# Attention terms for both edge ends computed in the node pass and gathered by source and destination, replacing the per-block destination projection

A Trainium2 kernel in raw Bass, reviewed for correctness before it was run.

## The reference

~~~python
import numpy as np
import jax
import jax.numpy as jnp
def _softmax(x, axis=-1):
    return jax.nn.softmax(x, axis=axis)
def _gelu(x):
    return jax.nn.gelu(x, approximate=True)
def _silu(x):
    return jax.nn.silu(x)
def _sigmoid(x):
    return jax.nn.sigmoid(x)
def _layernorm(x, axis=-1, eps=1e-05):
    m = jnp.mean(x, axis=axis, keepdims=True)
    v = jnp.var(x, axis=axis, keepdims=True)
    return (x - m) / jnp.sqrt(v + eps)
def _scatter_add(tgt, idx, src, axis=0):
    return tgt.at[idx].add(src)
def _segment_sum(src, seg, n):
    return jax.ops.segment_sum(src, seg, n)
kernel_name = 'mk_gnn_resnorm_d1_gnn_r32_aa9f8e'
def setup_inputs(seed: int=0):
    np.random.seed(seed)
    _w = jnp.asarray
    def _rec_inputs():
        import jax
        import jax.numpy as jnp
        _gk = jax.random.key(seed)
        x = -0.0001394 + 0.9999 * jax.random.normal(jax.random.fold_in(_gk, 1), (50000, 768), jnp.float32)
        src = jax.random.randint(jax.random.fold_in(_gk, 2), (25000,), 0, 50000, jnp.int32)
        dst = jnp.minimum((50000 * jax.random.uniform(jax.random.fold_in(_gk, 3), (25000,)) ** 2.0).astype(jnp.int32), 49999)
        _o = jnp.argsort(dst, stable=True)
        src = src[_o]
        dst = dst[_o]
        return (x, src, dst)
    x, src, dst = _rec_inputs()
    def _L0_gnn_setup():
        import jax, jax.numpy as jnp
        import numpy as np
        N = 50000
        E = 250000
        H = 12
        D = 64
        NEG_SLOPE = 0.2
        key = jax.random.key(seed)
        k1, k2, k3, k4, k5, k6, k7 = jax.random.split(key, 7)
        h = jax.random.normal(k1, (N, H * D), dtype=jnp.float32)
        src = jnp.concatenate([jnp.arange(N, dtype=jnp.int32), jax.random.randint(k2, (E - N,), 0, N, dtype=jnp.int32)])
        dst = jnp.concatenate([jnp.arange(N, dtype=jnp.int32), jax.random.randint(k3, (E - N,), 0, N, dtype=jnp.int32)])
        xav = 1.414 / np.sqrt(D)
        W_fc = jax.random.normal(k4, (D, D), dtype=jnp.float32) * xav
        attn_l = jax.random.normal(k5, (H, D), dtype=jnp.float32) * 0.15
        attn_r = jax.random.normal(k6, (H, D), dtype=jnp.float32) * 0.15
        W_res = jax.random.normal(k7, (D, D), dtype=jnp.float32) * xav
        return {'h': h, 'W_fc': W_fc, 'attn_l': attn_l, 'attn_r': attn_r, 'W_res': W_res, 'src': src, 'dst': dst}
    _L0_gnn_all = _L0_gnn_setup()
    _L0_gnn_in = {k: v for k, v in _L0_gnn_all.items() if k in ('W_fc', 'attn_l', 'attn_r', 'W_res')}
    del _L0_gnn_all
    return {'x': x, 'src': src, 'dst': dst, 'L0_gnn_W_fc': _L0_gnn_in['W_fc'], 'L0_gnn_attn_l': _L0_gnn_in['attn_l'], 'L0_gnn_attn_r': _L0_gnn_in['attn_r'], 'L0_gnn_W_res': _L0_gnn_in['W_res']}
def reference(x, src, dst, L0_gnn_W_fc, L0_gnn_attn_l, L0_gnn_attn_r, L0_gnn_W_res):
    import jax
    import jax.numpy as jnp
    def _L0_gnn_ref(h, W_fc, attn_l, attn_r, W_res, src, dst):
        import jax, jax.numpy as jnp
        import numpy as np
        N = 50000
        E = 250000
        H = 12
        D = 64
        NEG_SLOPE = 0.2
        n = h.shape[0]
        hh = h.reshape(n, H, D)
        ft = jnp.einsum('nhd,ed->nhe', hh, W_fc)
        a1 = jnp.einsum('nhd,hd->nh', ft, attn_l)
        a2 = jnp.einsum('nhd,hd->nh', ft, attn_r)
        e = jax.nn.leaky_relu(a1[src] + a2[dst], negative_slope=NEG_SLOPE)
        m = jax.ops.segment_max(e, dst, num_segments=n)
        ee = jnp.exp(e - m[dst])
        denom = jax.ops.segment_sum(ee, dst, num_segments=n)
        alpha = ee / denom[dst]
        agg = jax.ops.segment_sum(alpha[:, :, None] * ft[src], dst, num_segments=n)
        res = jnp.einsum('nhd,ed->nhe', hh, W_res)
        return jax.nn.relu((res + agg).reshape(n, H * D))
    x = _layernorm(x + _L0_gnn_ref(x, L0_gnn_W_fc, L0_gnn_attn_l, L0_gnn_attn_r, L0_gnn_W_res, src, dst), axis=-1)
    return x
_drawn_inputs = setup_inputs
def setup_inputs(seed=0):
    import zlib
    import numpy as np
    out = dict(_drawn_inputs(seed))
    spreads = {}
    factors = {}
    for name, (base, spread) in spreads.items():
        noise = np.random.default_rng([zlib.crc32(name.encode()), seed]).standard_normal(out[name].shape)
        drawn = base * np.exp(spread * noise) if base else spread * noise
        out[name] = jnp.asarray(drawn.astype(out[name].dtype))
    for name, factor in factors.items():
        out[name] = (out[name] * factor).astype(out[name].dtype)
    return out
~~~

## The kernel before

This version passed the check below.

Parts that the change does not touch are left out, as marked.

~~~python
from contextlib import ExitStack
import concourse.bass as bass
from concourse import mybir
H, D = 12, 64
F = H * D
P = 128
C = F // P
PAIR = 2 * D + 2
EPS = 1e-5
SLOPE = 0.2
BIG = 1 << 20
APART = 1.0e33
LOWEST = -2.0e38
def gnn_program(nc, x, W_fc, attn_l, attn_r, W_res, cols, rows, out, LEVELS):
    fp32, i32 = mybir.dt.float32, mybir.dt.int32
    ALU, ACT = mybir.AluOpType, mybir.ActivationFunctionType
    N = x.shape[0]
    G = 2 * P
    NG = -(-N // G)
    LAST0 = N - G
    FRESH = (NG - 1) * G - LAST0
    S = 6
    LAG = 6
    table = nc.dram_tensor("attention_terms", [N, H], fp32).ap()
    ctx = ExitStack()
    with ctx:
        def sb(name, shape, dt=fp32):
            return ctx.enter_context(nc.sbuf_tensor(name, shape, dt))
        def sem(name):
            return ctx.enter_context(nc.semaphore(name))
        def wait(eng, s, value):
            if not (isinstance(value, int) and value <= 0):
                eng.wait_ge(s, value)
        def hold(eng, s, value):
            if not (isinstance(value, int) and value <= 0):
                eng.wait_ge(s, value)
                eng.sem_inc(held, 1)
        psum = ctx.enter_context(nc.psum_tensor("psum", [P, 8 * 512], fp32))
        ident = sb("ident", [P, P])
        wtmp = sb("wtmp", [D, 3, D])
        attn_rows = sb("attn_rows", [H, 2, D])
        attn_cols = sb("attn_cols", [D, 2, H])
        w_node = sb("w_node", [P, C, PAIR])
        w_agg = sb("w_agg", [P, P])
        w_a2 = sb("w_a2", [P, C, 2])
        half = sb("half", [P, 1])
        zero1 = sb("zero1", [P, 1])
        held = sem("held")
        s_const, s_w, s_attn = sem("s_const"), sem("s_w"), sem("s_attn")
        s_attn_t, s_attn_c, s_wt, s_wset, s_u, s_uc = (sem(n) for n in
            ("s_attn_t", "s_attn_c", "s_wt", "s_wset", "s_u", "s_uc"))
        with nc.Block() as block:
            @block.sync
            def _(sp):
                for m, w in enumerate((W_fc, W_res, W_fc)):
                    sp.dma_start(wtmp[:, m, :], w).then_inc(s_w, 16)
                for m, a in enumerate((attn_l, attn_r)):
                    sp.dma_start(attn_rows[:, m, :], a).then_inc(s_attn, 16)
            @block.gpsimd
            def _(pool):
                nc.gpsimd.memset(ident[:], 0.0).then_inc(s_const, 1)
                nc.gpsimd.memset(half[:], -0.5).then_inc(s_const, 1)
                nc.gpsimd.memset(zero1[:], 0.0).then_inc(s_const, 1)
                nc.gpsimd.memset(w_node[:], 0.0).then_inc(s_const, 1)
                nc.gpsimd.memset(w_agg[:], 0.0).then_inc(s_const, 1)
                nc.gpsimd.memset(w_a2[:], 0.0).then_inc(s_const, 1)
                pool.wait_ge(s_const, 6)
                nc.gpsimd.affine_select(out=ident[:], in_=ident[:], compare_op=ALU.not_equal, fill=1.0, base=0,
                                        pattern=[[-1, P]], channel_multiplier=1).then_inc(s_const, 1)
            fc_res = psum[:, 0:D]
            res_fc = psum[:, 512:512 + D]
            aT = psum[0:D, 1024:1024 + 2 * H]
            ups = psum[:, 1536:1536 + 2 * H]
            @block.tensor
            def _(pe):
                pe.wait_ge(s_const, 7)
                pe.wait_ge(s_attn, 32)
                pe.wait_ge(s_w, 48)
                for m in range(2):
                    last = nc.tensor.transpose(aT[:, m * H:(m + 1) * H], attn_rows[:, m, :], ident[0:H, 0:H])
                last.then_inc(s_attn_t, 1)
                nc.tensor.transpose(fc_res, wtmp[:, 0:2, :].rearrange("e m d -> e (m d)"), ident[0:D, 0:D])
                nc.tensor.transpose(res_fc, wtmp[:, 1:3, :].rearrange("e m d -> e (m d)"), ident[0:D, 0:D]
                                    ).then_inc(s_wt, 1)
                pe.wait_ge(s_attn_c, 1)
                nc.tensor.matmul(ups[0:D, :], wtmp[0:D, 0, :], attn_cols[:, :, :].rearrange("p m h -> p (m h)"),
                                 start=True, stop=True)
                nc.tensor.matmul(ups[D:P, :], wtmp[0:D, 0, :], attn_cols[:, :, :].rearrange("p m h -> p (m h)"),
                                 start=True, stop=True).then_inc(s_u, 1)
            @block.vector
            def _(dve):
                dve.wait_ge(s_attn_t, 1)
                nc.vector.tensor_copy(attn_cols[:, :, :].rearrange("p m h -> p (m h)"), aT).then_inc(s_attn_c, 1)
                dve.wait_ge(s_wt, 1)
                dve.wait_ge(s_const, 7)
                nc.vector.tensor_copy(w_agg[0:D, 0:D], fc_res[0:D, :]).then_inc(s_wset, 1)
                nc.vector.tensor_copy(w_agg[D:P, D:P], res_fc[D:P, :]).then_inc(s_wset, 1)
                for c in range(C):
                    nc.vector.tensor_copy(w_node[0:D, c, 0:D], res_fc[0:D, :]).then_inc(s_wset, 1)
                    nc.vector.tensor_copy(w_node[D:P, c, D:2 * D], fc_res[D:P, :]).then_inc(s_wset, 1)
                dve.wait_ge(s_u, 1)
                for c in range(C):
                    for i in range(2):
                        part, h = slice(i * D, (i + 1) * D), 2 * c + i
                        nc.vector.tensor_copy(w_node[part, c, 2 * D + i:2 * D + i + 1], ups[part, h:h + 1]
                                              ).then_inc(s_uc, 1)
                        nc.vector.tensor_copy(w_a2[part, c, i:i + 1], ups[part, H + h:H + h + 1]).then_inc(s_uc, 1)
        with ExitStack() as phase:
            def buf(name, shape, dt=fp32):
                return phase.enter_context(nc.sbuf_tensor(name, shape, dt))
            xin = buf("xin", [P, S, 2, F])
            res = buf("res", [P, S, 2, F])
            terms = buf("terms", [P, S, 2, H])
            xT = buf("xT", [P, 2, F])
            junk = buf("junk", [P, 2, F])
            part = buf("part", [P, S, 2, 2])
            negmean = buf("negmean", [P, S, 2, 1])
            ssq = buf("ssq", [P, S, 2, 1])
            var = buf("var", [P, S, 2, 1])
            rstd = buf("rstd", [P, S, 2, 1])
            loaded = [sem(f"loaded{s}") for s in range(S)]
            stored = [sem(f"stored{s}") for s in range(S)]
            xT_ready, xT_copied, proj_ready, proj_used, terms_used = (sem(n) for n in
                ("xT_ready", "xT_copied", "proj_ready", "proj_used", "terms_used"))
# ... lines 125 to 143 left out
            def first_row(lap, s):
                return LAST0 if isinstance(lap, int) and S * lap + s == NG - 1 else lap * (S * G) + s * G
            def dram_rows(t, lap, s, n):
                return t[bass.ds(first_row(lap, s), G), :].rearrange("(p j) f -> p j f", j=2) if not isinstance(
                    lap, int) else t[first_row(lap, s):first_row(lap, s) + G, :].rearrange("(p j) f -> p j f", j=2)
            with nc.Block() as block:
                @block.sync
                def _(sp):
                    def store(lap, s):
                        is_last = isinstance(lap, int) and S * lap + s == NG - 1
                        p0 = FRESH // 2 if is_last else 0
                        hold(sp, out_ready, 2 * S * lap + 2 * s + 2)
                        sp.dma_start(dram_rows(out, lap, s, F)[p0:P], res[p0:P, s]).then_inc(stored[s], 16)
                        sp.dma_start(dram_rows(table, lap, s, H)[p0:P], terms[p0:P, s]).then_inc(stored[s], 16)
                    def step(lap, s):
                        hold(sp, proj_used, 2 * S * (lap - 1) + 2 * (s + 1))
                        sp.dma_start(xin[:, s], dram_rows(x, lap, s, F)).then_inc(loaded[s], 16)
                        if not isinstance(lap, int) or S * lap + s >= LAG:
                            store(lap - (LAG - s + S - 1) // S, (s - LAG) % S)
                    def flush():
                        for g in range(NG - LAG, NG):
                            store(g // S, g % S)
                        for i in range(S):
                            sp.wait_ge(stored[i], 32 * (-(-(NG - i) // S)))
                    laps(sp, step, flush)
                @block.tensor
                def _(pe):
                    def project(lap, s, j):
# ... lines 172 to 176 left out
                        for c in range(C):
                            last = nc.tensor.matmul(ps[:, c // 3, c % 3, :], xT[:, t % 2, c * P:(c + 1) * P],
                                                    w_node[:, c, :], start=True, stop=True)
                        last.then_inc(proj_ready, 1)
                    def step(lap, s):
                        for j in range(2):
# ... lines 183 to 186 left out
                            for c in range(C):
                                last = nc.tensor.transpose(xT_ps(t)[:, c * P:(c + 1) * P],
                                                           xin[:, s, j, c * P:(c + 1) * P], ident[:])
                            last.then_inc(xT_ready, 1)
                            if j:
                                project(lap, s, 0)
# ... lines 193 to 219 left out
                def _(dve):
                    def step(lap, s):
                        for j in range(2):
                            t = 2 * s + j
                            dve.wait_ge(proj_ready, 2 * S * lap + t + 1)
                            if j == 0:
                                wait(dve, stored[s], 32 * lap)
                            ps = proj_ps(t)
                            nc.vector.tensor_copy(terms[:, s, j, :].rearrange("p (b c w) -> p b c w", b=2, c=3),
                                                  ps[:, :, :, 2 * D:PAIR]).then_inc(terms_used, 1)
                            for b in range(2):
                                cut = slice(b * (F // 2), (b + 1) * (F // 2))
                                last = nc.vector.scalar_tensor_tensor(
# ... lines 233 to 235 left out
                                    op0=ALU.max, op1=ALU.add, accum_out=part[:, s, j, b:b + 1])
                            last.then_inc(proj_used, 1)
                            if s > 1 or not isinstance(lap, int) or lap:
                                normalise(*((lap, s - 2) if s > 1 else (lap - 1, s + S - 2)), j)
                    def normalise(lap, s, j):
                        dve.wait_ge(rstd_ready, 2 * S * lap + 2 * s + 2)
                        nc.vector.tensor_scalar(res[:, s, j, :], res[:, s, j, :], negmean[:, s, j, :],
                                                rstd[:, s, j, :], ALU.add, ALU.mult).then_inc(out_ready, 1)
                    def flush():
                        for g in (NG - 2, NG - 1):
# ... lines 246 to 248 left out
                @block.gpsimd
                def _(pool):
                    def finish(lap, s):
                        hold(pool, ssq_ready, 2 * S * lap + 2 * s + 2)
# ... lines 253 to 257 left out
                    def step(lap, s):
                        for j in range(2):
                            t = 2 * s + j
                            hold(pool, proj_used, 2 * S * lap + t + 1)
                            nc.gpsimd.tensor_scalar(negmean[:, s, j, :], part[:, s, j, 0:1], part[:, s, j, 1:2],
                                                    -1.0 / F, ALU.add, ALU.mult).then_inc(mean_ready, 1)
                        if s or not isinstance(lap, int) or lap:
                            finish(*((lap, s - 1) if s else (lap - 1, S - 1)))
# ... lines 266 to 269 left out
        NBLK = sum(LEVELS)
        FIRST = [sum(LEVELS[:k]) for k in range(len(LEVELS))]
        with ExitStack() as phase:
            def buf(name, shape, dt=fp32):
                return phase.enter_context(nc.sbuf_tensor(name, shape, dt))
            R = 8
            passed_terms = [nc.dram_tensor(f"passed_terms{k}", [2 * m, 2 * H], fp32).ap()
                            for k, m in enumerate(LEVELS[:-1])]
            passed_sums = [buf(f"passed_sums{k}", [P, C, 2 * m]) for k, m in enumerate(LEVELS[:-1])]
            RP = next(p for p in range(P, 0, -1) if NBLK % p == 0)
            apart_rows = nc.dram_tensor("apart_rows", [NBLK, P], fp32).ap()
            all_cols = buf("all_cols", [P, NBLK, 5], i32)
            flag = buf("flag", [P, 3, NBLK])
            rows_sb = buf("rows_sb", [RP, NBLK // RP, P + 1], i32)
            far = buf("far", [RP, NBLK // RP, P + 1])
            apart_sb = buf("apart_sb", [RP, NBLK // RP, P])
            idx = buf("idx", [P, R, 5], i32)
            out_idx = buf("out_idx", [P, R], i32)
            dst_row = buf("dst_row", [P, R, P], i32)
            apart = buf("apart", [H, R, P + 1])
            xs = buf("xs", [P, R, F])
            xd = buf("xd", [P, R, F])
            edge_terms = buf("edge_terms", [P, R, 2 * H])
            same = buf("same", [P, 4, P])
            xdT = buf("xdT", [P, 4, F])
            raw = buf("raw", [P, 2, H])
            score = buf("score", [P, 2, H])
            ahead = buf("ahead", [H, 2, P])
            top = buf("top", [H, 2, P])
            below = buf("below", [H, 2, P])
            weightT = buf("weightT", [H, 2, P])
            wmd = buf("wmd", [P, 4, 3 * H])
# ... lines 302 to 308 left out
            negmean2 = buf("negmean2", [P, R, 1])
            ssq2 = buf("ssq2", [P, R, 1])
            var2 = buf("var2", [P, R, 1])
            rstd2 = buf("rstd2", [P, R, 1])
            proj = psum[:, 0:F]
            turned = psum[:, 2 * 512:2 * 512 + F]
            zT = psum[:, 4 * 512:4 * 512 + F]
            scoreT_ps = psum[0:H, 7 * 512:7 * 512 + P]
            wm_ps = psum[:, 7 * 512 + P:7 * 512 + P + 2 * H]
            a2_ps = psum[:, 6 * 512:6 * 512 + H]
            den_ps = psum[:, 7 * 512 + P + 2 * H:7 * 512 + P + 3 * H]
            def sems(names):
                return [sem(n) for n in names.split()]
            (cols_in, flags_set, sidx_set, idx_ready, cleared, keep0, far_set, apart_done, apart_out) = sems(
                "cols_in flags_set sidx_set idx_ready cleared keep0 far_set apart_done apart_out")
            rows_in, apart_in, xs_in, xd_in, terms_in, out_done = ([sem(f"{n}{s}") for s in range(R)] for n in
                ("rows_in", "apart_in", "xs_in", "xd_in", "terms_in", "out_done"))
            terms_out = [sem(f"terms_out{q}") for q in range(4)]
            (idx_set, out_idx_set, rstd_set) = sems("idx_set out_idx_set rstd_set")
            (wm_done, z_done, a2_done, den_done, xd_turned, scoreT_done, sums_turned, proj_done) = sems(
                "wm_done z_done a2_done den_done xd_turned scoreT_done sums_turned proj_done")
            (ssq_set, xdT_set, aggT_set, exp_done, sums_taken) = sems("ssq_set xdT_set aggT_set exp_done sums_taken")
            (wm_set, raw_set, score_set, res_set, mean_set, rden_set, alpha_set, den_set, y_set, ahead_set, top_set,
             below_set, same_set, var_set, norm_set, passed_set) = sems(
                "wm_set raw_set score_set res_set mean_set rden_set alpha_set den_set y_set ahead_set top_set "
                "below_set same_set var_set norm_set passed_set")
            class Blk:
                def __init__(self, lap, s):
                    self.lap, self.s = lap + s // R, s % R
                    self.n = self.s + R * self.lap
                    static = isinstance(self.n, int)
                    self.level = max(k for k, f in enumerate(FIRST) if f <= self.n) if static and self.n >= 0 else 0
                    self.j = self.n - FIRST[self.level]
                    self.there = not static or 0 <= self.n < NBLK
# ... lines 343 to 348 left out
            AHEAD, BEHIND = 6, 5
# ... lines 350 to 367 left out
            with nc.Block() as block:
                @block.sync
                def _(sp):
                    sp.dma_start(all_cols[:], cols).then_inc(cols_in, 16)
                    sp.dma_start(rows_sb[:], rows.rearrange("(p k) w -> p k w", p=RP)).then_inc(rows_in[0], 16)
                    sp.wait_ge(apart_done, 1)
                    sp.dma_start(apart_rows.rearrange("(p k) w -> p k w", p=RP), apart_sb[:]).then_inc(apart_out, 16)
                    sp.wait_ge(apart_out, 16)
                    def step(blk):
                        if b := blk(4):
# ... lines 378 to 390 left out
                def _(pool):
                    nc.gpsimd.memset(apart[:, :, 0:1], 0.0).then_inc(cleared, 1)
                    nc.gpsimd.memset(edge_terms[:], 0.0).then_inc(cleared, 1)
                    nc.gpsimd.memset(xd[:], 0.0).then_inc(cleared, 1)
                    nc.gpsimd.memset(xs[:], 0.0).then_inc(cleared, 1)
                    pool.wait_ge(cleared, 4)
                    pool.wait_ge(idx_ready, 2)
                    def gather(b, dest, source, k, done):
                        nc.gpsimd.indirect_dma_start(
                            out=dest, out_offset=None, in_=source,
                            in_offset=bass.IndirectOffsetOnAxis(ap=idx[:, b.s, k:k + 1], axis=0),
                            bounds_check=N - 1, oob_is_err=False).then_inc(done[b.s], 16)
                    def take(b):
                        for q in range(4 if b.j == 0 else 0):
                            pool.wait_ge(terms_out[q], 16 * len([n for n in range(FIRST[b.level]) if n % 4 == q]))
                        e0, e1 = b.j * P, min((b.j + 1) * P, 2 * LEVELS[b.level - 1])
                        pool.dma_start(edge_terms[0:e1 - e0, b.s, :], passed_terms[b.level - 1][e0:e1, :]
                                       ).then_inc(terms_in[b.s], 16)
                    def pair(b, nxt):
                        return 2 if nxt else 1
                    def step(blk):
                        if b := blk(5):
                            if b.s % 2 == 0:
                                w = pair(b, blk(6))
                                hold(pool, res_set, b.n + w - R)
                                nc.gpsimd.tensor_copy(idx[:, b.s:b.s + w, :], all_cols[:, b.pick(w), :]
                                                      ).then_inc(idx_set, w)
                                hold(pool, idx_set, b.n + w)
                            gather(b, xd[:, b.s, :], x, 1, xd_in)
                            if not b.level:
                                gather(b, edge_terms[:, b.s, 0:H], table, 0, terms_in)
                            else:
                                take(b)
                        if (b := blk(4)) and not b.level:
                            gather(b, xs[:, b.s, :], x, 0, xs_in)
                        if (b := blk(-3)) and b.s % 2 == 0:
                            w = pair(b, blk(-2))
                            hold(pool, var_set, b.n + w)
                            nc.gpsimd.tensor_tensor(rstd2[:, b.s:b.s + w, 0], var2[:, b.s:b.s + w, 0],
                                                    half[:].to_broadcast([P, w]), ALU.pow).then_inc(rstd_set, w)
                        if b := blk(-5):
# ... lines 432 to 444 left out
                    for s in range(R):
                        pool.wait_ge(out_done[s], 16 * len(range(s, NBLK, R)))
                @block.tensor
                def _(pe):
                    def step(blk):
                        if b := blk():
                            pe.wait_ge(y_set, b.n + 1)
                            wait(pe, aggT_set, b.n)
                            for c in range(C):
                                last = nc.tensor.matmul(zT[:, c * P:(c + 1) * P], y[:, b.i, c * P:(c + 1) * P],
                                                        same[:, b.q, :], start=True, stop=True)
                            last.then_inc(z_done, 1)
                        if b := blk(1):
                            hold(pe, exp_done, b.n + 1)
                            hold(pe, below_set, b.n + 1)
                            nc.tensor.transpose(wm_ps[:, 0:H], weightT[:, b.i, :], ident[0:H, 0:H])
                            nc.tensor.transpose(wm_ps[:, H:2 * H], top[:, b.i, :], ident[0:H, 0:H]
                                                ).then_inc(wm_done, 1)
                        if b := blk(3):
                            pe.wait_ge(xd_in[b.s], b.uses)
                            wait(pe, xdT_set, b.n)
                            if b.level:
                                wait(pe, sums_taken, b.n - LEVELS[0])
                            for c in range(C):
                                last = nc.tensor.transpose(turned[:, c * P:(c + 1) * P],
                                                           xd[:, b.s, c * P:(c + 1) * P], ident[:])
                            last.then_inc(xd_turned, 1)
                            if b.level:
                                pe.wait_ge(passed_set, FIRST[b.level])
                                pe.wait_ge(xdT_set, b.n + 1)
                                e0, e1 = b.j * P, min((b.j + 1) * P, 2 * LEVELS[b.level - 1])
                                for c in range(C):
                                    last = nc.tensor.transpose(turned[0:e1 - e0, c * P:(c + 1) * P],
                                                               passed_sums[b.level - 1][:, c, e0:e1], ident[:])
                                last.then_inc(sums_turned, 1)
                        if b := blk(1):
                            pe.wait_ge(wm_set, b.n + 1)
                            pe.wait_ge(same_set, b.n + 1)
                            nc.tensor.matmul(den_ps, same[:, b.q, :], wmd[:, b.q, 0:H], start=True, stop=True
                                             ).then_inc(den_done, 1)
                        if b := blk():
                            wait(pe, res_set, b.n)
# ... lines 487 to 489 left out
                        if b := blk(2):
                            pe.wait_ge(score_set, b.n + 1)
                            if blk(1):
                                pe.wait_ge(den_set, b.n)
                            nc.tensor.transpose(scoreT_ps, score[:, b.i, :], ident[:]).then_inc(scoreT_done, 1)
                        if b := blk():
                            pe.wait_ge(aggT_set, b.n + 1)
                            for c in range(C):
                                last = nc.tensor.matmul(proj[:, c * P:(c + 1) * P], aggT[:, b.q, c * P:(c + 1) * P],
                                                        w_agg[:], start=False, stop=(c in (3, C - 1)))
                            last.then_inc(proj_done, 1)
                        if (b := blk(3)) and not b.level:
                            pe.wait_ge(xdT_set, b.n + 1)
                            wait(pe, raw_set, b.n)
                            for c in range(C):
                                last = nc.tensor.matmul(a2_ps[:, 2 * c:2 * c + 2], xdT[:, b.q, c * P:(c + 1) * P],
                                                        w_a2[:, c, :], start=True, stop=True)
                            last.then_inc(a2_done, 1)
                    walk(pe, step)
                @block.scalar
                def _(act):
                    def step(blk):
                        if b := blk():
                            act.wait_ge(z_done, b.n + 1)
                            wait(act, proj_done, b.n - 3)
                            wait(act, passed_set, b.n - 3)
                            nc.scalar.copy(aggT[:, b.q, :], zT).then_inc(aggT_set, 1)
                        if b := blk(3):
                            act.wait_ge(xd_turned, b.n + 1)
                            wait(act, proj_done, b.n - 3)
                            nc.scalar.copy(xdT[:, b.q, :], turned).then_inc(xdT_set, 1)
                            if b.level:
                                e = min(P, 2 * LEVELS[b.level - 1] - b.j * P)
                                act.wait_ge(sums_turned, b.n + 1 - LEVELS[0])
                                wait(act, y_set, b.n - R + 1)
                                nc.scalar.copy(xs[0:e, b.s, :], turned[0:e, :]).then_inc(sums_taken, 1)
# ... lines 526 to 531 left out
                        if b := blk(2):
                            act.wait_ge(below_set, b.n + 1)
                            wait(act, wm_done, b.n - 1)
                            nc.scalar.activation(weightT[:, b.i, :], below[:, b.i, :], ACT.Exp).then_inc(exp_done, 1)
                    walk(act, step)
                @block.vector
                def _(dve):
# ... lines 539 to 543 left out
                    nc.vector.tensor_scalar(all_cols[:, :, 3], flag[:, 1, :], 0.0, None, ALU.is_equal
                                            ).then_inc(keep0, 1)
                    nc.vector.tensor_tensor(flag[:, 0, :], flag[:, 0, :], flag[:, 1, :], ALU.add).then_inc(flags_set, 1)
                    dve.wait_ge(flags_set, 4)
                    dve.wait_ge(keep0, 1)
                    nc.vector.memset(all_cols[0:1, :, 3], 1).then_inc(idx_ready, 1)
                    nc.vector.tensor_tensor(flag[:, 0, :], flag[:, 0, :], flag[:, 2, :], ALU.add).then_inc(flags_set, 1)
                    dve.wait_ge(flags_set, 5)
                    nc.vector.scalar_tensor_tensor(out=all_cols[:, :, 2], in0=flag[:, 0, :], scalar=float(BIG),
                                                   in1=all_cols[:, :, 1], op0=ALU.mult, op1=ALU.add
                                                   ).then_inc(idx_ready, 1)
                    dve.wait_ge(rows_in[0], 16)
                    nc.vector.tensor_scalar(far[:], rows_sb[:], APART, None, ALU.mult).then_inc(far_set, 1)
                    dve.wait_ge(far_set, 1)
                    nc.vector.tensor_tensor(apart_sb[:], far[:, :, 0:P], far[:, :, 1:P + 1], ALU.subtract
                                            ).then_inc(apart_done, 1)
                    dve.wait_ge(cleared, 4)
                    def step(blk):
                        if b := blk(-1):
                            dve.wait_ge(proj_done, b.n + 1)
                            wait(dve, out_done[b.s], b.uses - 16)
                            nc.vector.scalar_tensor_tensor(out=res2[:, b.s, :], in0=proj, scalar=0.0,
                                                           in1=xd[:, b.s, :], op0=ALU.max, op1=ALU.add,
                                                           accum_out=part2[:, b.s, :]).then_inc(res_set, 1)
                        if b := blk(2):
                            dve.wait_ge(terms_in[b.s], b.uses)
                            wait(dve, score_set, b.n - 1)
                            if not b.level:
                                dve.wait_ge(a2_done, b.n + 1)
                                nc.vector.tensor_tensor(raw[:, b.i, :], edge_terms[:, b.s, 0:H], a2_ps, ALU.add
                                                        ).then_inc(raw_set, 1)
                                dve.wait_ge(raw_set, b.n + 1)
                                wait(dve, scoreT_done, b.n - 1)
                                nc.vector.scalar_tensor_tensor(out=score[:, b.i, :], in0=raw[:, b.i, :], scalar=SLOPE,
                                                               in1=raw[:, b.i, :], op0=ALU.mult, op1=ALU.max
                                                               ).then_inc(score_set, 1)
                            else:
                                wait(dve, scoreT_done, b.n - 1)
                                nc.vector.tensor_copy(score[:, b.i, :], edge_terms[:, b.s, 0:H]).then_inc(score_set, 1)
                        if b := blk(1):
                            dve.wait_ge(wm_done, b.n + 1)
                            if b.level < len(LEVELS) - 1:
                                wait(dve, terms_out[b.q], b.quarter_uses() - 16)
                            wait(dve, alpha_set, b.n - 3)
                            if not b.level:
                                nc.vector.tensor_copy(wmd[:, b.q, 0:2 * H], wm_ps).then_inc(wm_set, 1)
                            else:
                                nc.vector.tensor_copy(wmd[:, b.q, H:2 * H], wm_ps[:, H:2 * H])
                                nc.vector.tensor_tensor(wmd[:, b.q, 0:H], wm_ps[:, 0:H],
                                                        edge_terms[:, b.s, H:2 * H], ALU.mult).then_inc(wm_set, 1)
                        if b := blk(-1):
                            dve.wait_ge(res_set, b.n + 1)
                            nc.vector.tensor_scalar(negmean2[:, b.s, :], part2[:, b.s, :], -1.0 / F, None, ALU.mult
                                                    ).then_inc(mean_set, 1)
                        if b := blk(-4):
                            dve.wait_ge(rstd_set, b.n + 1)
                            nc.vector.tensor_scalar(res2[:, b.s, :], res2[:, b.s, :], negmean2[:, b.s, :],
                                                    rstd2[:, b.s, :], ALU.add, ALU.mult).then_inc(norm_set, 1)
                        if b := blk(1):
                            dve.wait_ge(den_done, b.n + 1)
                            wait(dve, alpha_set, b.n - 1)
                            nc.vector.reciprocal(rden[:, b.i, :], den_ps).then_inc(rden_set, 1)
                            nc.vector.tensor_scalar(wmd[:, b.q, 2 * H:3 * H], den_ps, idx[:, b.s, 3:4], None, ALU.mult
                                                    ).then_inc(den_set, 1)
                        if b := blk(1):
# ... lines 609 to 613 left out
                            if not b.level:
                                dve.wait_ge(xs_in[b.s], b.uses)
                            else:
                                dve.wait_ge(sums_taken, b.n + 1 - LEVELS[0])
                            wait(dve, z_done, b.n - 1)
                            nc.vector.tensor_tensor(
                                y[:, b.i, :].rearrange("p (h d) -> p h d", d=D),
                                xs[:, b.s, :].rearrange("p (h d) -> p h d", d=D),
                                alpha[:, b.i, :].unsqueeze(2).to_broadcast([P, H, D]), ALU.mult).then_inc(y_set, 1)
                        if (b := blk(-1)) and b.level < len(LEVELS) - 1:
                            dve.wait_ge(aggT_set, b.n + 1)
# ... lines 625 to 629 left out
                        if (b := blk(-3)) and b.s % 2 == 0:
                            w = 2 if blk(-2) else 1
                            dve.wait_ge(ssq_set, b.n + w)
                            nc.vector.tensor_scalar(var2[:, b.s:b.s + w, :], ssq2[:, b.s:b.s + w, :], 1.0 / F, EPS,
                                                    ALU.mult, ALU.add).then_inc(var_set, w)
                        if b := blk(2):
                            dve.wait_ge(scoreT_done, b.n + 1)
                            dve.wait_ge(apart_in[b.s], b.uses)
                            wait(dve, top_set, b.n - 1)
                            nc.vector.tensor_tensor_scan(ahead[:, b.i, :], apart[:, b.s, 0:P], scoreT_ps,
                                                         LOWEST, ALU.add, ALU.max).then_inc(ahead_set, 1)
                            dve.wait_ge(ahead_set, b.n + 1)
                            wait(dve, wm_done, b.n - 1)
                            nc.vector.tensor_tensor_scan(top[:, b.i, ::-1], apart[:, b.s, P:0:-1],
                                                         ahead[:, b.i, ::-1], LOWEST, ALU.add, ALU.max
# ... lines 645 to 651 left out
                            dve.wait_ge(idx_set, b.n + 1)
                            wait(dve, z_done, b.n - 3)
                            nc.vector.tensor_scalar(same[:, b.q, :], dst_row[:, b.s, :], idx[:, b.s, 1:2], None,
                                                    ALU.is_equal).then_inc(same_set, 1)
                    walk(dve, step)
_INS = ['x', 'L0_gnn_W_fc', 'L0_gnn_attn_l', 'L0_gnn_attn_r', 'L0_gnn_W_res']
def kernel(**inputs):
# ... lines 659 to 689 left out
    for name, a in named.items():
        arrays[f"in_{name}_dram"] = a
        args.append(nc.dram_tensor(f"in_{name}_dram", a.shape, _mybir.dt.from_np(a.dtype), kind="ExternalInput").ap())
    args.append(nc.dram_tensor("out_0_dram", x.shape, _mybir.dt.float32, kind="ExternalOutput").ap())
# ... lines 694 to 697 left out
~~~

## The change

The node pass already projects every row through `w_node`. Widening `PAIR` by two columns per chunk lets the same matmul yield both attention terms, so the DRAM table holds 24 values per node. In the edge pass each block gathers one table row by destination and one by source, and the Vector engine adds the matching halves. This removes the six small matmuls per block with `w_a2`, their PSUM bank and their semaphore. Blocks of later levels keep their layout in half 0 of `edge_terms`, with the completion count doubled so that one wait serves both kinds of block.

~~~diff
--- before.py
+++ after.py
@@ -4,9 +4,9 @@
 H, D = 12, 64
 F = H * D
 P = 128
 C = F // P
-PAIR = 2 * D + 2
+PAIR = 2 * D + 4
 EPS = 1e-5
 SLOPE = 0.2
 BIG = 1 << 20
 APART = 1.0e33
@@ -20,9 +20,9 @@
     LAST0 = N - G
     FRESH = (NG - 1) * G - LAST0
     S = 6
     LAG = 6
-    table = nc.dram_tensor("attention_terms", [N, H], fp32).ap()
+    table = nc.dram_tensor("attention_terms", [N, 4 * C], fp32).ap()
     ctx = ExitStack()
     with ctx:
         def sb(name, shape, dt=fp32):
             return ctx.enter_context(nc.sbuf_tensor(name, shape, dt))
@@ -41,9 +41,8 @@
         attn_rows = sb("attn_rows", [H, 2, D])
         attn_cols = sb("attn_cols", [D, 2, H])
         w_node = sb("w_node", [P, C, PAIR])
         w_agg = sb("w_agg", [P, P])
-        w_a2 = sb("w_a2", [P, C, 2])
         half = sb("half", [P, 1])
         zero1 = sb("zero1", [P, 1])
         held = sem("held")
         s_const, s_w, s_attn = sem("s_const"), sem("s_w"), sem("s_attn")
@@ -62,19 +61,18 @@
                 nc.gpsimd.memset(half[:], -0.5).then_inc(s_const, 1)
                 nc.gpsimd.memset(zero1[:], 0.0).then_inc(s_const, 1)
                 nc.gpsimd.memset(w_node[:], 0.0).then_inc(s_const, 1)
                 nc.gpsimd.memset(w_agg[:], 0.0).then_inc(s_const, 1)
-                nc.gpsimd.memset(w_a2[:], 0.0).then_inc(s_const, 1)
-                pool.wait_ge(s_const, 6)
+                pool.wait_ge(s_const, 5)
                 nc.gpsimd.affine_select(out=ident[:], in_=ident[:], compare_op=ALU.not_equal, fill=1.0, base=0,
                                         pattern=[[-1, P]], channel_multiplier=1).then_inc(s_const, 1)
             fc_res = psum[:, 0:D]
             res_fc = psum[:, 512:512 + D]
             aT = psum[0:D, 1024:1024 + 2 * H]
             ups = psum[:, 1536:1536 + 2 * H]
             @block.tensor
             def _(pe):
-                pe.wait_ge(s_const, 7)
+                pe.wait_ge(s_const, 6)
                 pe.wait_ge(s_attn, 32)
                 pe.wait_ge(s_w, 48)
                 for m in range(2):
                     last = nc.tensor.transpose(aT[:, m * H:(m + 1) * H], attn_rows[:, m, :], ident[0:H, 0:H])
@@ -91,27 +89,27 @@
             def _(dve):
                 dve.wait_ge(s_attn_t, 1)
                 nc.vector.tensor_copy(attn_cols[:, :, :].rearrange("p m h -> p (m h)"), aT).then_inc(s_attn_c, 1)
                 dve.wait_ge(s_wt, 1)
-                dve.wait_ge(s_const, 7)
+                dve.wait_ge(s_const, 6)
                 nc.vector.tensor_copy(w_agg[0:D, 0:D], fc_res[0:D, :]).then_inc(s_wset, 1)
                 nc.vector.tensor_copy(w_agg[D:P, D:P], res_fc[D:P, :]).then_inc(s_wset, 1)
                 for c in range(C):
                     nc.vector.tensor_copy(w_node[0:D, c, 0:D], res_fc[0:D, :]).then_inc(s_wset, 1)
                     nc.vector.tensor_copy(w_node[D:P, c, D:2 * D], fc_res[D:P, :]).then_inc(s_wset, 1)
                 dve.wait_ge(s_u, 1)
                 for c in range(C):
-                    for i in range(2):
-                        part, h = slice(i * D, (i + 1) * D), 2 * c + i
-                        nc.vector.tensor_copy(w_node[part, c, 2 * D + i:2 * D + i + 1], ups[part, h:h + 1]
-                                              ).then_inc(s_uc, 1)
-                        nc.vector.tensor_copy(w_a2[part, c, i:i + 1], ups[part, H + h:H + h + 1]).then_inc(s_uc, 1)
+                    for m in range(2):
+                        for i in range(2):
+                            nc.vector.tensor_copy(w_node[i * D:(i + 1) * D, c, 2 * D + 2 * (1 - m) + i:2 * D + 2 * (1 - m) + i + 1],
+                                                  ups[i * D:(i + 1) * D, m * H + 2 * c + i:m * H + 2 * c + i + 1]
+                                                  ).then_inc(s_uc, 1)
         with ExitStack() as phase:
             def buf(name, shape, dt=fp32):
                 return phase.enter_context(nc.sbuf_tensor(name, shape, dt))
             xin = buf("xin", [P, S, 2, F])
             res = buf("res", [P, S, 2, F])
-            terms = buf("terms", [P, S, 2, H])
+            terms = buf("terms", [P, S, 2, 4 * C])
             xT = buf("xT", [P, 2, F])
             junk = buf("junk", [P, 2, F])
             part = buf("part", [P, S, 2, 2])
             negmean = buf("negmean", [P, S, 2, 1])
@@ -153,9 +151,9 @@
                         is_last = isinstance(lap, int) and S * lap + s == NG - 1
                         p0 = FRESH // 2 if is_last else 0
                         hold(sp, out_ready, 2 * S * lap + 2 * s + 2)
                         sp.dma_start(dram_rows(out, lap, s, F)[p0:P], res[p0:P, s]).then_inc(stored[s], 16)
-                        sp.dma_start(dram_rows(table, lap, s, H)[p0:P], terms[p0:P, s]).then_inc(stored[s], 16)
+                        sp.dma_start(dram_rows(table, lap, s, 4 * C)[p0:P], terms[p0:P, s]).then_inc(stored[s], 16)
                     def step(lap, s):
                         hold(sp, proj_used, 2 * S * (lap - 1) + 2 * (s + 1))
                         sp.dma_start(xin[:, s], dram_rows(x, lap, s, F)).then_inc(loaded[s], 16)
                         if not isinstance(lap, int) or S * lap + s >= LAG:
@@ -288,9 +286,9 @@
             dst_row = buf("dst_row", [P, R, P], i32)
             apart = buf("apart", [H, R, P + 1])
             xs = buf("xs", [P, R, F])
             xd = buf("xd", [P, R, F])
-            edge_terms = buf("edge_terms", [P, R, 2 * H])
+            edge_terms = buf("edge_terms", [P, R, 2, 4 * C])
             same = buf("same", [P, 4, P])
             xdT = buf("xdT", [P, 4, F])
             raw = buf("raw", [P, 2, H])
             score = buf("score", [P, 2, H])
@@ -314,9 +312,8 @@
             turned = psum[:, 2 * 512:2 * 512 + F]
             zT = psum[:, 4 * 512:4 * 512 + F]
             scoreT_ps = psum[0:H, 7 * 512:7 * 512 + P]
             wm_ps = psum[:, 7 * 512 + P:7 * 512 + P + 2 * H]
-            a2_ps = psum[:, 6 * 512:6 * 512 + H]
             den_ps = psum[:, 7 * 512 + P + 2 * H:7 * 512 + P + 3 * H]
             def sems(names):
                 return [sem(n) for n in names.split()]
             (cols_in, flags_set, sidx_set, idx_ready, cleared, keep0, far_set, apart_done, apart_out) = sems(
@@ -324,10 +321,10 @@
             rows_in, apart_in, xs_in, xd_in, terms_in, out_done = ([sem(f"{n}{s}") for s in range(R)] for n in
                 ("rows_in", "apart_in", "xs_in", "xd_in", "terms_in", "out_done"))
             terms_out = [sem(f"terms_out{q}") for q in range(4)]
             (idx_set, out_idx_set, rstd_set) = sems("idx_set out_idx_set rstd_set")
-            (wm_done, z_done, a2_done, den_done, xd_turned, scoreT_done, sums_turned, proj_done) = sems(
-                "wm_done z_done a2_done den_done xd_turned scoreT_done sums_turned proj_done")
+            (wm_done, z_done, den_done, xd_turned, scoreT_done, sums_turned, proj_done) = sems(
+                "wm_done z_done den_done xd_turned scoreT_done sums_turned proj_done")
             (ssq_set, xdT_set, aggT_set, exp_done, sums_taken) = sems("ssq_set xdT_set aggT_set exp_done sums_taken")
             (wm_set, raw_set, score_set, res_set, mean_set, rden_set, alpha_set, den_set, y_set, ahead_set, top_set,
              below_set, same_set, var_set, norm_set, passed_set) = sems(
                 "wm_set raw_set score_set res_set mean_set rden_set alpha_set den_set y_set ahead_set top_set "
@@ -403,10 +400,10 @@
                     def take(b):
                         for q in range(4 if b.j == 0 else 0):
                             pool.wait_ge(terms_out[q], 16 * len([n for n in range(FIRST[b.level]) if n % 4 == q]))
                         e0, e1 = b.j * P, min((b.j + 1) * P, 2 * LEVELS[b.level - 1])
-                        pool.dma_start(edge_terms[0:e1 - e0, b.s, :], passed_terms[b.level - 1][e0:e1, :]
-                                       ).then_inc(terms_in[b.s], 16)
+                        pool.dma_start(edge_terms[0:e1 - e0, b.s, 0, :], passed_terms[b.level - 1][e0:e1, :]
+                                       ).then_inc(terms_in[b.s], 32)
                     def pair(b, nxt):
                         return 2 if nxt else 1
                     def step(blk):
                         if b := blk(5):
@@ -417,9 +414,10 @@
                                                       ).then_inc(idx_set, w)
                                 hold(pool, idx_set, b.n + w)
                             gather(b, xd[:, b.s, :], x, 1, xd_in)
                             if not b.level:
-                                gather(b, edge_terms[:, b.s, 0:H], table, 0, terms_in)
+                                gather(b, edge_terms[:, b.s, 1, :], table, 1, terms_in)
+                                gather(b, edge_terms[:, b.s, 0, :], table, 0, terms_in)
                             else:
                                 take(b)
                         if (b := blk(4)) and not b.level:
                             gather(b, xs[:, b.s, :], x, 0, xs_in)
@@ -497,15 +495,8 @@
                             for c in range(C):
                                 last = nc.tensor.matmul(proj[:, c * P:(c + 1) * P], aggT[:, b.q, c * P:(c + 1) * P],
                                                         w_agg[:], start=False, stop=(c in (3, C - 1)))
                             last.then_inc(proj_done, 1)
-                        if (b := blk(3)) and not b.level:
-                            pe.wait_ge(xdT_set, b.n + 1)
-                            wait(pe, raw_set, b.n)
-                            for c in range(C):
-                                last = nc.tensor.matmul(a2_ps[:, 2 * c:2 * c + 2], xdT[:, b.q, c * P:(c + 1) * P],
-                                                        w_a2[:, c, :], start=True, stop=True)
-                            last.then_inc(a2_done, 1)
                     walk(pe, step)
                 @block.scalar
                 def _(act):
                     def step(blk):
@@ -565,22 +556,24 @@
                             nc.vector.scalar_tensor_tensor(out=res2[:, b.s, :], in0=proj, scalar=0.0,
                                                            in1=xd[:, b.s, :], op0=ALU.max, op1=ALU.add,
                                                            accum_out=part2[:, b.s, :]).then_inc(res_set, 1)
                         if b := blk(2):
-                            dve.wait_ge(terms_in[b.s], b.uses)
+                            dve.wait_ge(terms_in[b.s], 2 * b.uses)
                             wait(dve, score_set, b.n - 1)
                             if not b.level:
-                                dve.wait_ge(a2_done, b.n + 1)
-                                nc.vector.tensor_tensor(raw[:, b.i, :], edge_terms[:, b.s, 0:H], a2_ps, ALU.add
-                                                        ).then_inc(raw_set, 1)
+                                nc.vector.tensor_tensor(
+                                    raw[:, b.i, :].rearrange("p (c m) -> p c m", m=2),
+                                    edge_terms[:, b.s, 1, :].rearrange("p (c w) -> p c w", w=4)[:, :, 0:2],
+                                    edge_terms[:, b.s, 0, :].rearrange("p (c w) -> p c w", w=4)[:, :, 2:4],
+                                    ALU.add).then_inc(raw_set, 1)
                                 dve.wait_ge(raw_set, b.n + 1)
                                 wait(dve, scoreT_done, b.n - 1)
                                 nc.vector.scalar_tensor_tensor(out=score[:, b.i, :], in0=raw[:, b.i, :], scalar=SLOPE,
                                                                in1=raw[:, b.i, :], op0=ALU.mult, op1=ALU.max
                                                                ).then_inc(score_set, 1)
                             else:
                                 wait(dve, scoreT_done, b.n - 1)
-                                nc.vector.tensor_copy(score[:, b.i, :], edge_terms[:, b.s, 0:H]).then_inc(score_set, 1)
+                                nc.vector.tensor_copy(score[:, b.i, :], edge_terms[:, b.s, 0, 0:H]).then_inc(score_set, 1)
                         if b := blk(1):
                             dve.wait_ge(wm_done, b.n + 1)
                             if b.level < len(LEVELS) - 1:
                                 wait(dve, terms_out[b.q], b.quarter_uses() - 16)
@@ -589,9 +582,9 @@
                                 nc.vector.tensor_copy(wmd[:, b.q, 0:2 * H], wm_ps).then_inc(wm_set, 1)
                             else:
                                 nc.vector.tensor_copy(wmd[:, b.q, H:2 * H], wm_ps[:, H:2 * H])
                                 nc.vector.tensor_tensor(wmd[:, b.q, 0:H], wm_ps[:, 0:H],
-                                                        edge_terms[:, b.s, H:2 * H], ALU.mult).then_inc(wm_set, 1)
+                                                        edge_terms[:, b.s, 0, H:2 * H], ALU.mult).then_inc(wm_set, 1)
                         if b := blk(-1):
                             dve.wait_ge(res_set, b.n + 1)
                             nc.vector.tensor_scalar(negmean2[:, b.s, :], part2[:, b.s, :], -1.0 / F, None, ALU.mult
                                                     ).then_inc(mean_set, 1)
~~~

## The check

The check is the build for the chip, then a run in the instruction-level simulator with its race detector on. The run must end, and the outputs must be finite and agree with the reference within bounds. The ways it can end:

A. it passes
B. a data race: two accesses to the same memory (SBUF, PSUM or DRAM) that nothing orders, a PSUM bank conflict among them
C. a semaphore race: a wait that different increments can meet, or an increment or clear that is not ordered with a wait and can change what the wait sees
D. deadlock or hang: instructions wait on each other for ever, whether the build finds the cycle, the simulator stops, or the run times out
E. NaN or inf turns up in an output or on the way
F. wrong values: finite, but they differ from the reference by more than the check allows
G. a read of memory that was never written or still holds another tile's data, or an access out of bounds
H. the build refuses the kernel: no space, an operand or instruction that the hardware rules do not allow, or a check of the builder such as low-precision accumulation
I. the chip stops the program with an error

## The review, before the run

**Column layout.** For m=0 (`attn_l`) the copy targets columns `2D+2+i`, and for m=1 (`attn_r`) it targets `2D+i`. Each chunk of a table row is therefore [a2, a2, a1, a1]. The edge pass takes `[:, :, 0:2]` from half 1 (gathered with k=1, the index that also fetches `xd`) and `[:, :, 2:4]` from half 0 (k=0, as for `xs`). That is a2[dst] + a1[src]. `raw` is viewed as (c m) with m=2, so head 2c+i is correct.

**Shapes.** Three chunks of 132 fp32 are 396 columns, under the 512 of a bank. `ps[:, :, :, 2*D:PAIR]` is [P,2,3,4] and fills 24 columns of `terms`. `passed_terms` rows are 2H=24, equal to 4C. SBUF grows by under 1 KiB in either phase.

**Setup counts.** There are five memsets, then the select: `pool.wait_ge(s_const, 5)` and two waits at 6. This is consistent.

**`terms_in`.** Level 0 issues two gathers of 16 each. A later-level block issues one DMA with 32. The wait is `2 * b.uses`, assuming `uses` is 16 per lap as its other waits imply, so 32 per lap. No wait accepts 16, so one finished gather cannot release the reader. The next lap's gathers sit behind `hold(pool, res_set, b.n + w - R)`, which follows the earlier DVE wait, so increments of two laps do not mix. The increment of 32 on one DMA is unusual. The Trainium skill's "DMA: Bandwidth & Descriptors" describes larger multiples of 16 as supported, with the issuer adding the excess.

**Overwriting `edge_terms`.** The raw add is followed by `dve.wait_ge(raw_set, b.n + 1)`. `res_set` for that block comes later on the same engine and gates the slot's next gather. `idx` is protected by the same chain.

**Lost orderings.** The deleted PE code held `pe.wait_ge(xdT_set, b.n + 1)`, and the projection reads `xdT` later. Within a level, the transpose of the following block still does `wait(pe, xdT_set, b.n)`, which covers block n before its projection. The final block has no follower, but it is a later-level block and takes the remaining `pe.wait_ge(xdT_set, b.n + 1)`.

On the ACT side, reuse of `xdT` is guarded by `proj_done`. DVE's read of `xd` at `blk(-1)` follows `proj_done`, hence PE's `xd_in` wait. `raw` is guarded by `score_set`. Bank 7 traffic is still chained by `below_set`, `wm_set` and `den_set`. `a2_done` ordered nothing else. Removing waits adds no cycle.

**Uninitialised reads.** `memset(edge_terms[:], 0.0)` covers both halves, and both Pool and DVE wait on `cleared`. Skipped out-of-range rows keep finite data.

**Least trusted place: padded rows of later levels.** Before, columns H:2H were written only by `take`, so rows past `e1-e0` kept zero denominators. Now the level-0 source gather fills those columns, and such rows carry old attention terms as weights.

With 25000 edges, LEVELS should be 196, 4, 1. Blocks 199 and 200 then hold 8 real rows and 120 padded ones. The weights matter if `same` links a padded row to a real destination.

The last level-0 block has 40 real edges and 88 padded ones with non-zero exponential weights. Its padding must therefore already use a destination no node owns. Its last row carries that destination upward.

The earlier version also needed this run to contain a non-zero weight. Otherwise `reciprocal(den_ps)` would give inf, and zero times inf would spoil `zT`. The stale weights therefore stay in the padding run, whose scatter index is out of range. Its denominator is a sum of about 120 signed terms: finite, and practically never zero. The host code that sets the padding is not shown, so some risk remains.

**Numerics.** The products are the same fp32 products as before, only computed earlier. The table stores are waited for in the flush (`32 * ...` on `stored`) before the edge block starts.

Chances: A 81, B 3, C 2, D 1, E 2, F 5, G 1, H 4, I 1.

Forecast: A

## The result

The version passed the check.

## Why

**One count for two kinds of block.** At level 0, two gathers each add 16 to `terms_in[b.s]`. A later-level block issues one DMA with `.then_inc(terms_in[b.s], 32)`. DVE waits for `2 * b.uses`. The definition of `uses` is left out, but the single gather on `xd_in` is awaited with plain `b.uses`, so it grows by 16 per lap and the new wait by 32.

No wait stops at 16, so one landed gather cannot release the add. Laps do not mix, because `hold(pool, res_set, b.n + w - R)` keeps the next gathers of the slot behind DVE work that follows the wait. Leaving `take` at 16 would have starved the first later-level wait. Leaving the wait at `b.uses` would have let the add start while one half was still arriving.

**Column order.** The setup puts `attn_l` (m=0) at `2 * D + 2 + i` and `attn_r` (m=1) at `2 * D + i`. The add takes columns `0:2` of half 1, gathered with index 1 (destination), and `2:4` of half 0, gathered with index 0 (source). That is a2[dst] + a1[src] for head 2c+i. Swapping either slice, or the two indices, would have given finite wrong scores.

**Orderings that went with the deleted matmuls.** At level 0 the removed code held `pe.wait_ge(xdT_set, b.n + 1)`. The next block's transpose still does `wait(pe, xdT_set, b.n)`. Within a level it runs on the same engine, trips before the projection of the current block. The last block is of a later level and has its own wait on `xdT_set`. The last block of level 0 has neither of these; there `hold(pe, exp_done, b.n + 1)` covers it, since ACT issues that Exp after its copy into `xdT`.

PE's wait on `raw_set` protected only `a2_ps`, which is gone. `raw` itself is reused behind `wait(dve, score_set, b.n - 1)`.

**Reuse of `edge_terms`.** The reads at `blk(2)` and `blk(1)` precede the `res_set` increment of the same block in DVE order, and that increment gates the slot's next gather. With w=2 the hold needs `res_set` at n-6, which covers blocks n-8 and n-7, the previous users of the two slots.

**Padded rows.** Both halves are cleared by `memset(edge_terms[:], 0.0)`, with `pool.wait_ge(cleared, 4)` ahead of the gathers, so no byte is read unwritten. In later levels, rows past `e1-e0` now hold level-0 terms in columns H:2H, where the earlier version kept zeros.

If LEVELS is 196, 4, 1, as 25000 edges suggest, blocks 199 and 200 use slots 7 and 0. Those slots last held blocks 191 and 192. The stale values are finite. They do no harm if padding belongs to a destination of its own whose output row is out of range and whose denominator does not come out at zero, since an infinite reciprocal there could spoil `zT` for real rows. The same separation must cover the padded scores, whose columns 0:H also changed content.

**Space and shapes.** Three chunks of 132 are 396 fp32 columns, inside a 512-column bank. The table row of `4 * C` is 24 values, as is a `passed_terms` row of `2 * H`.

**What the evidence does not settle.** The pass shows that the outputs are finite and close, and that no race was flagged. It does not show how the host pads, how near zero the padded denominator comes, or what other edge counts would do. Those were not run.

## On a chip

The run was in the simulator only; the chip run is not run. The Trainium skill's page "DMA: Bandwidth & Descriptors" says Pool adds the excess of a DMA increment above 16 and that only the full count means the data has landed, which fits the wait at multiples of 32. Nothing shown settles how the chip's indirect gather treats the out-of-range rows that padding may use.

## The review in hindsight

The forecast was right. Two steps decided it. The first was the count on `terms_in`: 16 + 16 against one increment of 32, with "No wait accepts 16, so one finished gather cannot release the reader." The second was the search for what else the deleted `pe.wait_ge(xdT_set, b.n + 1)` had been ordering, including the case of the final block, which has no follower.

The review also named the place with the least cover: the padded rows of later levels, whose columns H:2H no longer stay zero. It reasoned from the earlier version's pass that the padding run must already hold a non-zero weight and be dropped at the scatter. That is a reasonable inference, but it leans on host code that is left out, and the review said so.

One gap is real but small. The review followed only the stale weights. The scores of the same rows, copied from `edge_terms[:, b.s, 0, 0:H]`, changed content too, from source terms alone to a mix of both kinds. They were stale in both versions, so the same separation of the padding run has to cover them.

## What to carry to other kernels

When a change deletes an instruction block, list every wait inside it and find, for each, which later access relied on it and which remaining wait covers that access, the last trip included.

When several DMAs share a semaphore and the wait on it grows by a fixed step per use, check that every path that feeds it adds that step, that the reader waits for the full total, and that the next use cannot start adding before that wait is met; the Trainium skill's DMA page says an intermediate value does not tell which bytes have landed.

When a buffer gains a wider writer, look for readers that relied on the untouched part staying zero.
